# A change to a kernel

A Trainium2 kernel in raw Bass. Each change is traced through the code before it is run; then its result is given, and at the end why.

## The inputs

From the reference program:

~~~python
kernel_name = 'mk_gnn_preln_d2_gnn_r32_71ac7e'
~~~

The reference program's inputs, by name, type and shape:

~~~text
x: float32 [3125, 128]
src: int32 [53125]
dst: int32 [53125]
edge_attr_128: float32 [53125, 128]
L0_gnn_W1l: float32 [128, 128]
L0_gnn_b1: float32 [128]
L0_gnn_W1r: float32 [128, 128]
L0_gnn_W2l: float32 [128, 128]
L0_gnn_b2: float32 [128]
L0_gnn_W2r: float32 [128, 128]
L0_gnn_W3l: float32 [128, 128]
L0_gnn_b3: float32 [128]
L0_gnn_W3r: float32 [128, 128]
L1_gnn_We1: float32 [128, 128]
L1_gnn_be1: float32 [128]
L1_gnn_We2: float32 [128, 128]
L1_gnn_be2: float32 [128]
L1_gnn_Wu1: float32 [128, 128]
L1_gnn_bu1: float32 [128]
L1_gnn_Wu2: float32 [128, 128]
L1_gnn_bu2: float32 [128]
L1_gnn_eps: float32 [1]
~~~

## The kernel

This version passes the check below. Parts that the changes do not touch are left out, as marked.

~~~python
from contextlib import ExitStack
import numpy as np
import concourse.bass as bass
from concourse import mybir
ALU = mybir.AluOpType
# ... lines 6 to 11 stand in the diff
U8 = mybir.dt.uint8
F8 = mybir.dt.float8e4
P = 128
D = 128
BANK = 512
EPS_LN = 1e-5
ROUND = 12582912.0
UNIT = 2.0 ** -9
LAYERS = 3
SAGE = ("W1l", "W1r", "W2l", "W2r", "W3l", "W3r")
GINE = ("We1", "We2", "Wu1", "Wu2")
class Shapes:
    def __init__(self, n_nodes, n_edges):
        self.N, self.E = n_nodes, n_edges
        self.NP = 125
        self.NB = n_nodes // self.NP
        self.EP = 125
        self.TG = 5
        self.NG = n_edges // (self.EP * self.TG)
        self.NT = self.NG * self.TG
        assert self.NP * self.NB == n_nodes and self.NT * self.EP == n_edges and self.NG % 2 == 1
        self.CH = -(-n_nodes // BANK)
        self.NBC = 4
        self.NC = -(-self.NB // self.NBC)
# ... lines 36 to 41 left out
        self.FT = -(-n_edges // P)
# ... lines 43 to 55 left out
        self.DG = self.NT // self.DT
        self.GB = self.DG + 1
        self.DW = 20
        self.NX = 27
# ... lines 60 to 62 left out
    def cols(self, c):
        return c * self.NBC * self.NP, self.node_end[c]
    def tile(self, g):
        return min(g * self.FTG, self.FT - 1) if g < self.FG else self.FT
    def tiles(self, g):
        return self.tile(g + 1) - self.tile(g)
# ... lines 69 to 80 left out
    def pieces(self, g):
        lo, hi = self.window[g]
        return [(c, max(lo, self.cols(c)[0]), min(hi, self.node_end[c])) for c in range(self.NC)
                if max(lo, self.cols(c)[0]) < min(hi, self.node_end[c])]
    def blocks(self, c):
# ... lines 86 to 94 stand in the diff
        for c in range(s.NC):
            self.put("cent0", 8 + 2 * c, c)
            self.put("square0", 8 + 2 * c, c)
# ... lines 98 to 109 left out
        self.units = {}
        ends = self.dense(s)
        for n, e in enumerate(ends):
# ... lines 113 to 132 left out
            else:
# ... lines 134 to 137 left out
                self.put("std", o + 2, q)
                self.put("inv", o + 2, q)
                self.put("rows", o + 2, q)
# ... lines 141 to 148 stand in the diff
        return self.at.get((name, slot), [])
# ... lines 150 to 161 stand in the diff
            lo, hi = s.cols(n % s.NC)
            cost = (hi - lo) / (s.NBC * s.NP)
# ... lines 164 to 170 stand in the diff
                    budget += cost
                    self.units.setdefault(slot, []).append((n, b, i))
            ends.append(slot)
        return ends
RING = 10
# ... lines 176 to 182 stand in the diff
    v = base[:, offset:offset + n]
    if dt != U8:
        v = v.bitcast(dt)
    if len(dims) == 2:
        v = v.rearrange("p (a b) -> p a b", b=dims[1])
    if len(dims) == 3:
        v = v.rearrange("p (a b c) -> p a b c", b=dims[1], c=dims[2])
    return v, offset + -(-n // 32) * 32
def fast_path(nc, s, t, table, counts, inv, outT, spill):
    plan = Plan(s)
    NC, NB, NP, EP, GB, NT, N = s.NC, s.NB, s.NP, s.EP, s.GB, s.NT, s.N
# ... lines 194 to 206 stand in the diff
    TAKE, MIX, SUM, UP, ACTIVE, DOWN, ADD, STORE = 1, 2, 3, 3, 3, 4, 5, 9
    END = G + STORE + 1
    FLAG, KEEP = 12, 13
    with ExitStack() as ctx:
        k = {}
        def sb(name, shape, dt=F32):
# ... lines 213 to 247 stand in the diff
        firsts, o = carve(early, o, (2, NT), I32)
        quot, o = carve(early, o, (NT,), F32)
        tmp, o = carve(early, o, (3, NT), F32)
# ... lines 251 to 256 left out
        order_gt, o = carve(flat, o, (NT,), F32)
        viol, o = carve(flat, o, (4 * NT + 2 * G,), F32)
        bound, o = carve(flat, o, (2, G), F32)
# ... lines 260 to 268 stand in the diff
        place_i, place = sb("place_i", [P, 1], I32), sb("place", [P, 1])
        std0, shift0 = sb("std0", [P, NB]), sb("shift0", [P, NB])
        cinv, rstd = sb("cinv", [P, NB]), sb("rstd", [P, NB])
        sem = semaphores(nc, ctx, "f_")
# ... lines 273 to 278 left out
        onehots, nexts_in, summed, kept = sem("onehots"), sem("nexts_in"), sem("summed"), sem("kept")
        centred0, squared0, var0_ready, std0_ready, scaled0, normed0, hT_kept = (
            sem("centred0"), sem("squared0"), sem("var0_ready"), sem("std0_ready"), sem("scaled0"), sem("normed0"),
# ... lines 282 to 287 stand in the diff
                                                         sem("active"), sem("x2_ready"))
        joined, own_kept = sem("joined"), sem("own_kept")
        count_out = sem("count_out")
        count_in = [sem(f"count_in{i}") for i in range(2)]
        counted, clipped, rcnt_ready, inv_out = sem("counted"), sem("clipped"), sem("rcnt_ready"), sem("inv_out")
        rcnt_in = [sem(f"rcnt_in{i}") for i in range(2)]
# ... lines 294 to 300 stand in the diff
        ea_in = [sem(f"ea_in{i}") for i in range(EA)]
# ... lines 302 to 309 left out
        cleared, repeats = sem("cleared"), sem("repeats")
        def build_ps(g):
            return (g % KEPT) * BANK
        def dense_ps(n):
            return (3 + n % 2) * BANK
        O_PS, T_PS, COUNT_PS = 5 * BANK, 6 * BANK, 7 * BANK
# ... lines 316 to 321 left out
        def width(c):
            lo, hi = s.cols(c)
            return hi - lo
        def at(a, c):
            lo, hi = s.cols(c)
            return a[:, lo:hi]
        def h_rows(c):
            b = s.blocks(c)
            return x_rows[0:NP, b[0]:b[-1] + 1, :].rearrange("p b d -> p (b d)")
        def columns(a, c):
            b = s.blocks(c)
            return a[0:NP, b[0]:b[-1] + 1]
# ... lines 334 to 344 stand in the diff
            o = (ZS if g in s.picked else s.by_rows(g) % ZS) * BANK + j * D
            return ps[:, o:o + D]
# ... lines 347 to 349 left out
        def edge_columns(g):
            return t["edge_attr_T"][:, s.tile(g) * P:s.tile(g + 1) * P]
# ... lines 352 to 354 left out
        def node_ps(c, i):
            o = i * BANK if c == NC - 1 else (ZS + 1 + AG + i) * BANK
            return ps[:, o:o + width(c)]
# ... lines 358 to 364 stand in the diff
        def node_due(g, offset):
            return [c for c in range(NC) if s.node_group[c] + offset == g]
        block = ctx.enter_context(nc.Block())
        @block.sync
        def _(sp):
            sp.dma_start(src_idx[0:EP, 0:HEAD], t["src_pt"][:, 0:HEAD]).then_inc(idx_in, 16)
# ... lines 371 to 375 left out
            sp.dma_start(src_idx[0:EP, HEAD:NT], t["src_pt"][:, HEAD:NT]).then_inc(idx_rest, 16)
            for i in range(2):
                sp.dma_start(firsts[0:EP, i, HEAD:NT],
                             t["firsts"][i * NT + HEAD:(i + 1) * NT].partition_broadcast(EP)).then_inc(dst_rest, 16)
            sp.dma_start(dst_idx[0:EP, HEAD:NT], t["dst_pt"][:, HEAD:NT]).then_inc(dst_rest, 16)
# ... lines 381 to 402 left out
            for q in range(NC):
                lo, hi = s.cols(q)
                sp.wait_ge(kept, s.build_group[q] + 1)
                sp.dma_start(counts[:, lo:hi].rearrange("(a b) n -> a b n", a=1),
                             adj[P - 1:P, :, lo:hi]).then_inc(count_out, 16)
                sp.wait_ge(count_out, 16 * (q + 1))
                sp.dma_start(c25[0:NB, lo:hi], counts[:, lo:hi]).then_inc(count_in[q % 2], 16)
                if q >= DIRECT:
                    continue
                sp.wait_ge(rcnt_ready, q + 1)
                sp.dma_start(in_nodes(inv, q).rearrange("(b p) -> p b", p=NP), columns(cinv, q),
# ... lines 414 to 426 stand in the diff
                             ).then_inc(rows_out[c % 2], 16)
# ... lines 428 to 436 left out
            for g in range(END):
                if EA <= g < G:
                    sp.wait_ge(z_ready, g - EA + 1)
                    sp.dma_start(ea[:, g % EA, 0:s.tiles(g) * P], edge_columns(g)).then_inc(ea_in[g % EA], 16)
# ... lines 441 to 444 left out
                for c in node_due(g, STORE):
                    sp.wait_ge(node_added, c + 1)
                    sp.dma_start(at(outT, c), at(xT, c)).then_inc(stored, 16)
            sp.wait_ge(stored, 16 * NC)
        @block.gpsimd
        def _(pool):
# ... lines 451 to 456 stand in the diff
                               pattern=[[-1, P]], channel_multiplier=1).then_inc(eye, 1)
            pool.memset(unit[:, :], 1.0)
            pool.iota(place_i[:, :], pattern=[[0, 1]], base=CENTRE, channel_multiplier=1).then_inc(placed, 1)
# ... lines 460 to 463 left out
            pool.memset(lows[:, :, :, EVEN:P - 1], 0.0).then_inc(made, 1)
            pool.memset(lows[:, :, :, P - 1:P], 1.0).then_inc(made, 1)
# ... lines 466 to 479 stand in the diff
            for g in range(G):
                if g in s.picked:
                    continue
# ... lines 483 to 491 left out
        def _(dve):
            n = [0]
            def step(ins):
# ... lines 495 to 515 left out
            def invert0():
# ... lines 517 to 519 left out
                dve.scalar_tensor_tensor(out=shift0[0:NP, :], in0=ps[0:NP, MEAN0_PS:MEAN0_PS + NB], scalar=-1.0,
                                         in1=std0[0:NP, :],
                                         op0=ALU.mult, op1=ALU.mult).then_inc(scaled0, 1)
            def key_onehots(g):
                if g >= U - 1:
                    dve.wait_ge(summed, g - U + 2)
# ... lines 526 to 529 left out
                else:
# ... lines 531 to 534 left out
                    dve.tensor_scalar(lows[0:EP, slot, 1, 0:EVEN], iota[0:EP, 0:EVEN], low[0:EP, tt + 1:tt + 2],
                                      None, ALU.is_equal)
                dve.tensor_scalar(lows[0:EP, slot, 0, 0:EVEN], iota[0:EP, 0:EVEN], low[0:EP, tt:tt + 1],
# ... lines 538 to 548 stand in the diff
                dve.reciprocal(columns(rstd, c), columns(rstd, c)).then_inc(inverted, 1)
            def normalise0(c):
                for b in s.blocks(c):
# ... lines 552 to 555 left out
                    ins = dve.tensor_scalar(x_rows[0:NP, b, :], x_rows[0:NP, b, :], std0[0:NP, b:b + 1],
                                            shift0[0:NP, b:b + 1], ALU.mult, ALU.add)
                ins.then_inc(normed0, 1)
# ... lines 559 to 577 stand in the diff
                else:
                    inverse, sums = at(rcntT, q), ps[:, COUNT_PS:COUNT_PS + width(q)]
                dve.wait_ge(counted, q + 1)
                dve.tensor_scalar(inverse, sums, UNIT, None, ALU.max).then_inc(clipped, 1)
                dve.wait_ge(clipped, q + 1)
                dve.reciprocal(inverse, inverse).then_inc(rcnt_ready, 1)
            def mean_rows(i):
                c = i % NC
                dve.wait_ge(dense_done, i + 1)
# ... lines 587 to 591 left out
                if 2 <= i < NC + 2:
# ... lines 593 to 600 stand in the diff
                dve.wait_ge(mixed, i + 1)
                dve.tensor_tensor(work[:, i % 2, 0:width(c)], ps[:, O_PS:O_PS + width(c)], work[:, i % 2, 0:width(c)],
                                  ALU.add).then_inc(joined, 1)
            def keep_own(c):
# ... lines 605 to 609 left out
                dve.scalar_tensor_tensor(out=at(xT, c), in0=ps[:, O_PS:O_PS + width(c)], scalar=col["b3"][:, 0:1],
                                         in1=at(xT, c), op0=ALU.add, op1=ALU.add).then_inc(own_kept, 1)
            def add_residual(c):
                i = 2 * NC + c
                dve.wait_ge(agg_kept, i + 1)
                dve.wait_ge(own_kept, c + 1)
                dve.tensor_tensor(at(xT, c), at(xT, c), work[:, i % 2, 0:width(c)], ALU.add).then_inc(x2_ready, 1)
            def keep_rows(c):
                dve.wait_ge(rows_mixed, c + 1)
# ... lines 619 to 638 stand in the diff
            edge_keys(0, HEAD)
            dve.wait_ge(made, 3)
            for slot in range(plan.slots):
                for i in plan.due("nexts", slot):
# ... lines 643 to 648 stand in the diff
                for _ in plan.due("inv0", slot):
                    invert0()
                for c in plan.due("norm0", slot):
# ... lines 652 to 666 left out
                for c in plan.due("inv", slot):
# ... lines 668 to 675 stand in the diff
            dve.tensor_copy(be2parts[:, 0, :], be2[:, :]).then_inc(be2_ready, 1)
            dve.wait_ge(be2_ready, 3)
            dve.tensor_tensor(be2rest[:, :], be2[:, :], be2parts[:, 0, :], ALU.subtract).then_inc(be2_ready, 1)
# ... lines 679 to 681 left out
            dve.tensor_tensor(be2parts[:, 2, :], be2rest[:, :], be2parts[:, 1, :], ALU.subtract).then_inc(be2_ready, 1)
            def window_onehots(g):
                lo, hi = s.window[g]
# ... lines 685 to 722 left out
            DG = s.DG
# ... lines 724 to 751 left out
            def join_checks():
                dve.wait_ge(checked, 8 + len(small))
                dve.wait_ge(cleared, 1)
                dve.tensor_reduce(flag[0:1, 0:1], viol[0:1, 0:n_at[0]], AX.X, ALU.max).then_inc(flagged, 1)
# ... lines 756 to 759 left out
            def join_order():
                dve.wait_ge(flagged, 4)
# ... lines 762 to 768 stand in the diff
                dve.tensor_scalar(spill[0:1, 0:1], ps[0:1, 7 * BANK:7 * BANK + 1], 0.5, None,
# ... lines 770 to 816 left out
        @block.scalar
# ... lines 818 to 823 stand in the diff
                act.wait_ge(summed, g + 1)
                if g:
                    act.wait_ge(kept, g)
                act.copy(adj[:, :, bass.ds(base, s.DW)],
                         ps[:, build_ps(g):build_ps(g) + s.DW * NB].rearrange("p (w b) -> p b w", b=NB)
                         ).then_inc(kept, 1)
# ... lines 830 to 839 left out
            def square(c):
# ... lines 841 to 844 left out
                act.activation(late[:, c % 2, 0:width(c)], o, ACT.Square).then_inc(squared, 1)
                act.activation(at(hT, c), o, ACT.Relu).then_inc(normed, 1)
# ... lines 847 to 850 left out
            def split_high(j):
# ... lines 852 to 856 left out
                if l == 1:
                    act.wait_ge(lowest, NC)
# ... lines 859 to 870 stand in the diff
                act.activation(at(hT, c).rearrange("f (b p) -> f b p", p=NP),
                               ps[:, T_PS:T_PS + nb * D].rearrange("f (b p) -> f b p", p=D)[:, :, 0:NP], ACT.Relu
                               ).then_inc(hT_kept, 1)
            def activate(i):
# ... lines 875 to 877 left out
                if l == 0:
                    act.wait_ge(mixed, i + 1)
                    sums = ps[:, O_PS:O_PS + width(c)]
                else:
                    act.wait_ge(joined, i - NC + 1)
                    sums = work[:, i % 2, 0:width(c)]
                act.activation(at(hT, c), sums, ACT.Relu, bias=col[f"b{l + 1}"][:, 0:1]).then_inc(active, 1)
# ... lines 885 to 890 stand in the diff
                    square0(c)
                for c in plan.due("square", slot):
# ... lines 893 to 901 left out
                for c in plan.due("keep", slot):
# ... lines 903 to 909 stand in the diff
                    if c >= 2:
                        act.wait_ge(node_mixed, c - 1)
                    act.copy(aT[:, c % 2, 0:width(c)], agg_ps(c, *s.cols(c))).then_inc(taken, 1)
                for c in node_due(g, ACTIVE):
                    act.wait_ge(up_mixed, c + 1)
                    act.activation(at(hT, c), node_ps(c, 1), ACT.Gelu, bias=col["bu1"][:, 0:1]).then_inc(up_active, 1)
                if g < G:
                    w = s.tiles(g) * D
                    if g in s.picked:
                        act.wait_ge(z_ready, g + 1)
                        act.wait_ge(selected, NB * (s.picked.index(g) + 1))
# ... lines 921 to 928 left out
        def _(pe):
            pe.wait_ge(eye, 4)
            pe.wait_ge(made, 3)
            def sum_group(g):
                o, slot = build_ps(g), g % U
                if g >= KEPT:
                    pe.wait_ge(kept, g - KEPT + 1)
                pe.wait_ge(onehots, g + 1)
                wide = s.DW * NB if g == s.DG else s.A_COLS
                pe.matmul(ps[:, o:o + wide], lows[0:EP, slot, 0, :], keys[0:EP, slot, 0:wide], start=True,
# ... lines 939 to 945 stand in the diff
                                    keys[0:EP, slot, s.A_COLS:KEYS], start=False, stop=True, skip_group_check=True)
                ins.then_inc(summed, 1)
# ... lines 948 to 959 left out
            def variance0(c):
                lo, hi = s.cols(c)
# ... lines 962 to 972 left out
            def variance(c):
                lo, hi = s.cols(c)
# ... lines 975 to 979 left out
            def turn(j):
                l, c = j // NC, j % NC
                if l:
                    pe.wait_ge(active, j - NC + 1)
# ... lines 984 to 990 stand in the diff
                    if l:
# ... lines 992 to 997 left out
            def count(q):
                lo, hi = s.cols(q)
                pe.wait_ge(count_in[q % 2], 16 * (q // 2 + 1))
# ... lines 1001 to 1028 left out
            def mix_rows(c):
                pe.wait_ge(normed, c + 1)
                if c == 0:
                    pe.wait_ge(gine_in, 16 * len(GINE))
                    pe.wait_ge(kept, GB)
# ... lines 1034 to 1040 left out
            def dense_unit(i, b, p):
                l, c = i // NC, i % NC
                lo, hi = s.cols(c)
                if b == 0 and p == 0:
                    if i < NC:
                        pe.wait_ge(kept, s.build_group[c] + 1)
                    if i >= 2:
# ... lines 1048 to 1057 stand in the diff
                    sum_group(slot)
                for i, b, p in plan.units.get(slot, []):
# ... lines 1060 to 1076 left out
            def mix(g):
                pe.wait_ge(ea_in[g % EA], 16 * (g // EA + 1))
# ... lines 1079 to 1087 left out
            def take_sources(i, b):
                u, g = i * NB + b, s.picked[i]
                if b == 0:
                    if i:
                        pe.wait_ge(msg_ready, s.picked[i - 1] + 1)
                    else:
                        pe.wait_ge(lowest3, NC)
                        pe.wait_ge(rows_kept, NC)
# ... lines 1096 to 1102 stand in the diff
            def node_mix(c):
                lo, hi = s.cols(c)
# ... lines 1105 to 1116 left out
            def node_up(c):
                pe.wait_ge(node_summed, c + 1)
                pe.matmul(node_ps(c, 1), weights["Wu1"][:, :], at(uT, c), start=True, stop=True).then_inc(up_mixed, 1)
# ... lines 1120 to 1154 left out
    def sem(name):
        taken.append(nc.alloc_semaphore(prefix + name))
        return taken[-1]
# ... lines 1158 to 1164 left out
def layer_norm(nc, s, k, name):
    with ExitStack() as ctx:
        st = ctx.enter_context(nc.sbuf_tensor(name + "_st", [P, 4, s.NB], F32))
        sq = ctx.enter_context(nc.sbuf_tensor(name + "_sq", [P, s.NB, D], F32))
        sem = semaphores(nc, ctx, name)
# ... lines 1170 to 1177 left out
        def _(dve):
            n = [0]
            def step(ins):
# ... lines 1181 to 1194 left out
        def _(act):
            act.wait_ge(dn, 6)
            act.activation(st[0:s.NP, 0, :], st[0:s.NP, 3, :], ACT.Sqrt).then_inc(rt, 1)
def turn_rows(nc, s, k, table, weight, name):
    with ExitStack() as ctx:
        sem = semaphores(nc, ctx, name)
        turned, kept, mixed, out_ready, stored = sem("t"), sem("k"), sem("m"), sem("o"), sem("s")
# ... lines 1202 to 1206 left out
        def _(pe):
# ... lines 1208 to 1224 left out
        def _(dve):
# ... lines 1226 to 1239 left out
        def _(sp):
# ... lines 1241 to 1246 left out
def zero_sums(nc, s, k, n):
    with ExitStack() as ctx:
        block = ctx.enter_context(nc.Block())
        @block.tensor
        def _(pe):
# ... lines 1252 to 1254 left out
def take_sums(nc, s, k, first, n):
    with ExitStack() as ctx:
        block = ctx.enter_context(nc.Block())
        @block.vector
        def _(dve):
# ... lines 1260 to 1273 left out
def edge_pass(nc, s, t, k, table, kind, chunks, name):
# ... lines 1275 to 1281 left out
    with ExitStack() as ctx:
        def sb(n, shape, dt=F32):
            return ctx.enter_context(nc.sbuf_tensor(name + n, shape, dt))
        sem = semaphores(nc, ctx, name)
# ... lines 1286 to 1292 left out
        if gine:
            ea = sb("_ea", [P, 2, s.TG * s.EP])
            pre = sb("_pre", [P, R, D])
            msg = sb("_msg", [P, R, D])
            ea_in = [sem(f"_ea_in{h}") for h in range(2)]
            z_ready, pre_ready, msg_ready = sem("_z_ready"), sem("_pre_ready"), sem("_msg_ready")
        def z_ps(j):
            return k["ps"][0:s.EP, (6 + j % Z) * BANK:(6 + j % Z) * BANK + D]
        block = ctx.enter_context(nc.Block())
        if kind != "count":
            @block.gpsimd
            def _(pool):
                def step(i, j):
# ... lines 1306 to 1312 left out
        if gine:
            @block.sync
            def _(sp):
# ... lines 1316 to 1324 left out
        def _(dve):
# ... lines 1326 to 1329 left out
                dve.tensor_copy(slot_idx[0:s.EP, 0:LEAD], k["src_idx"][0:s.EP, 0:LEAD]).then_inc(slot_ready, LEAD)
            def step(i, j):
# ... lines 1332 to 1335 left out
                    ins = dve.tensor_scalar(onehot[0:s.EP, c * BANK:c * BANK + w], k["iota"][0:s.EP, 0:w],
                                            float((first + c) * BANK), dst[0:s.EP, bass.ds(tt, 1)],
                                            ALU.add, ALU.is_equal)
# ... lines 1339 to 1350 left out
        if gine:
            @block.scalar
            def _(act):
                act.sem_inc(msg_ready, R)
                def step(i, j):
# ... lines 1356 to 1361 left out
        def _(pe):
# ... lines 1363 to 1372 left out
            def step(i, j):
# ... lines 1374 to 1395 left out
def take_counts(nc, s, k):
    with ExitStack() as ctx:
# ... lines 1398 to 1400 left out
        def _(dve):
# ... lines 1402 to 1407 left out
def sage_nodes(nc, s, k, table, layer):
    last = layer == 3
    with ExitStack() as ctx:
        sem = semaphores(nc, ctx, f"nodes{layer}_")
# ... lines 1412 to 1416 left out
        def cols(name, c):
            return k[name][:, c * BANK:c * BANK + chunk(s, c)]
        @block.vector
        def _(dve):
# ... lines 1421 to 1428 left out
        def _(pe):
# ... lines 1430 to 1439 left out
        def _(act):
# ... lines 1441 to 1444 left out
        if not last:
            @block.sync
            def _(sp):
# ... lines 1448 to 1450 left out
def residual(nc, s, k):
    with ExitStack() as ctx:
        block = ctx.enter_context(nc.Block())
        @block.vector
        def _(dve):
            dve.tensor_tensor(k["x"][0:s.NP, :], k["x"][0:s.NP, :], k["hn"][0:s.NP, :], ALU.add)
def gine_nodes(nc, s, k, outT):
    with ExitStack() as ctx:
        sem = semaphores(nc, ctx, "gine_nodes_")
# ... lines 1460 to 1465 left out
        def cols(name, c):
            return k[name][:, c * BANK:c * BANK + chunk(s, c)]
        @block.vector
        def _(dve):
            for c in range(s.CH):
                dve.wait_ge(msg_mixed, c + 1)
                dve.scalar_tensor_tensor(out=cols("rcntT", c), in0=cols("hT", c), scalar=k["eps1"][:, 0:1],
                                         in1=cols("ps", c), op0=ALU.mult, op1=ALU.add).then_inc(u_ready, 1)
# ... lines 1474 to 1485 left out
        def _(pe):
# ... lines 1487 to 1507 left out
        def _(act):
# ... lines 1509 to 1512 left out
        def _(sp):
# ... lines 1514 to 1516 left out
def load_general(nc, s, t, k):
    names = ([(n, "L0_gnn_" + n + "T") for n in SAGE] + [(n, "L1_gnn_" + n) for n in GINE])
    with ExitStack() as ctx:
        sem = semaphores(nc, ctx)
# ... lines 1521 to 1525 left out
        def _(sp):
# ... lines 1527 to 1541 left out
        def _(pool):
# ... lines 1543 to 1549 left out
            pool.tensor_copy(k["iota"][:, :], iota_i[:, :])
        @block.vector
        def _(dve):
# ... lines 1553 to 1556 left out
def general_path(nc, s, t, table, outT):
    with ExitStack() as ctx:
# ... lines 1559 to 1562 left out
        k["ps"] = ctx.enter_context(nc.psum_tensor("ps", [P, 8 * BANK], F32))
        tensors(ident=([P, P], F32), hn=([P, s.NB * D], F32), eps1=([P, 1], F32), ones=([P, P], F32),
                src_idx=([P, s.NT + RING], I32), dst_abs=([P, s.NT], F32), iota=([P, BANK], F32),
# ... lines 1566 to 1605 left out
    ea = a.pop("edge_attr_128")
    tiles = np.arange(dst.size // 125)
# ... lines 1608 to 1638 left out
~~~

## The check

Each version is built for the chip and then run in the instruction-level simulator with its race detector on. The run must end, and the outputs must be finite and agree with the reference within bounds. A version can fail by a data race, a semaphore race, a deadlock, NaN or inf, wrong values, a read of memory that it has not written, or a refusal by the build. The simulator fills memory that was never written with NaN and refuses most reads of bytes that still belong to an earlier tile.

## Change 1, to the kernel above

~~~diff
--- before.py
+++ after.py
@@ -6,6 +6,7 @@
 ACT = mybir.ActivationFunctionType
 AX = mybir.AxisListType
 F32 = mybir.dt.float32
+F32R = mybir.dt.float32r
 BF16 = mybir.dt.bfloat16
 I32 = mybir.dt.int32
 F16 = mybir.dt.float16
@@ -86,9 +87,9 @@
         return range(c * self.NBC, min(self.NB, (c + 1) * self.NBC))
 class Plan:
     LEAD = 5
-    PARTS = 3
+    PARTS = (3, 2, 2)
     RATE = 2.3
-    AFTER = 9
+    AFTER = 8
     def __init__(self, s):
         self.GB = s.GB
         self.at = {}
@@ -141,8 +142,14 @@
                 self.put("rows_add", o + 2, q)
                 self.put("split", o + 2, q)
         self.slots = 1 + max(slot for _, slot in self.at)
+        self.after = min(slot for slot, units in self.units.items() if units[-1][0] >= s.NC)
         for g in range(0, s.GB, s.NX):
             self.put("nexts", max(0, g - 6), g // s.NX)
+        for slot, units in self.units.items():
+            for n, b, i in units:
+                if n >= s.NC and i == 0:
+                    assert slot >= s.GB
+                    self.put("expand", slot - 1, (n, b))
     def put(self, name, slot, i):
         self.at.setdefault((name, slot), []).append(i)
     def due(self, name, slot):
@@ -150,12 +157,9 @@
     def dve(self, slot):
         return min(slot + self.LEAD, max(slot, self.GB))
     def turn(self, slot, k):
-        later = slot + 6 if slot < self.GB else slot
         self.put("turn", slot, k)
         self.put("high", slot, k)
         self.put("rest", self.dve(slot), k)
-        self.put("mid", later, k)
-        self.put("low", self.dve(later), k)
     def dense(self, s):
         ends, slot, budget = [], 0, 0.0
         for n in range(LAYERS * s.NC):
@@ -164,7 +168,7 @@
             if n < s.NC:
                 slot, budget = (slot, budget) if slot > s.build_group[n] + 1 else (s.build_group[n] + 2, 0.0)
             for b in range(s.NB):
-                for i in range(self.PARTS):
+                for i in range(self.PARTS[n // s.NC]):
                     while budget >= (self.RATE if slot < s.GB else self.AFTER):
                         budget -= self.RATE if slot < s.GB else self.AFTER
                         slot += 1
@@ -176,7 +180,7 @@
 SB_RING = 5
 PS_RING = 2
 def carve(base, offset, dims, dt):
-    size = {F32: 4, I32: 4, F16: 2, BF16: 2, U8: 1}[dt]
+    size = {F32: 4, F32R: 4, I32: 4, F16: 2, BF16: 2, U8: 1}[dt]
     n = size
     for d in dims:
         n *= d
@@ -194,13 +198,14 @@
     T, G, W, FT = s.FTG, s.FG, s.W, s.FT
     U, KEPT = 5, 3
     EVEN = NP + NP % 2
-    CALM = GB + 8
+    CALM = [plan.after + 4 + 2 * c for c in range(NC)]
     KEYS = s.A_COLS + s.DW * NB - s.B_FROM
     CHUNK = s.NBC * NP
     HALF = 3 * s.NBC
     DIRECT = s.NC - 2
     HEAD = s.DT * s.NX
     EA, RW, ZS, PR, MS, OH, AG = 5, 6, 3, 3, 5, 5, 2
+    WIDE, NEXTS = 5, 3
     AHEAD, OH_AHEAD = 2, 2
     SELECT = 12
     CENTRE = NP * NB // 2
@@ -213,35 +218,53 @@
             k[name] = ctx.enter_context(nc.sbuf_tensor("f_" + name, shape, dt))
             return k[name]
         ps = ctx.enter_context(nc.psum_tensor("f_ps", [P, 8 * BANK], F32))
+        def slab(name, size):
+            base = -(-nc.sbuf_base // 32) * 32
+            sb(name, [P, size], U8)
+            assert nc.sbuf_base >= base + size
+            return base
+        def placed_at(name, shape, dt, offset):
+            k[name] = nc.alloc_sbuf_tensor_at("f_" + name, shape, dt, offset=offset)
+            return k[name]
         ident, mean, cent = sb("ident", [P, P]), sb("mean", [P, P]), sb("cent", [P, P])
         weights = {n: sb(n, [P, D]) for n in SAGE + GINE}
         col = {n: sb(n, [P, 1]) for n in ("b1", "b2", "b3", "bu1", "bu2", "eps1", "epsln")}
         be1, unit = sb("be1", [P, D]), sb("unit", [P, 1])
         be2, be2rest, be2parts = sb("be2", [P, D]), sb("be2rest", [P, D]), sb("be2parts", [P, 3, D], BF16)
         ones = sb("ones", [P, P], BF16)
-        src_idx = sb("src_idx", [P, NT], I32)
-        table_idx = sb("table_idx", [P, FT], I32)
         group_ends = sb("group_ends", [1, 2, G], I32)
         first, last = sb("first", [1, NT], I32), sb("last", [1, NT], I32)
-        key, low = sb("key", [P, NT]), sb("low", [P, NT])
         dst_abs = sb("dst_abs", [P, FT])
-        next_key = sb("next_key", [P, NT], F16)
+        by_edge = sb("by_edge", [P, 6080], U8)[:, :]
+        key, o = carve(by_edge, 0, (NT,), F32)
+        low, o = carve(by_edge, o, (NT,), F32)
+        src_idx, o = carve(by_edge, o, (NT,), I32)
+        next_key, _ = carve(by_edge, o, (NT,), F16)
+        late, o = carve(by_edge, 0, (2, CHUNK), F32)
+        table_idx, _ = carve(by_edge, o, (FT,), I32)
         iota = sb("iota", [P, CHUNK], F16)
         xT, hT, rcntT = sb("xT", [P, N]), sb("hT", [P, N]), sb("rcntT", [P, N])
-        parts = sb("parts", [P, 2 * 3, NB, D], BF16)
+        PAIR = 2 * NB * D * 4
+        second, third = slab("second", PAIR), slab("third", PAIR)
+        pair = [None, placed_at("pair2", [P, 2, NB, D], F32R, second), placed_at("pair3", [P, 2, NB, D], F32R, third)]
+        x_rows = placed_at("x_rows", [P, NB, D], F32, second)
+        parts3 = placed_at("parts3", [P, 3, NB, D], BF16, second)
+        rest3 = placed_at("rest3", [P, 2, s.NBC * D], F32, second + 3 * NB * D * 2)
+        parts1 = placed_at("parts1", [P, 3, NB, D], BF16, third)
+        rest1 = placed_at("rest1", [P, 2, s.NBC * D], F32, third + 3 * NB * D * 2)
         work = sb("work", [P, 2, CHUNK])
-        rest = sb("rest", [P, 2, s.NBC * D])
         c25 = sb("c25", [P, N], U8)
-        flag = sb("flag", [P, 4])
+        flag, worst = sb("flag", [P, 4]), sb("worst", [P, 8])
         adj = sb("adj", [P, NB, -(-(N + s.DW) // 4) * 4], U8)
         flat = adj[:, :, :].rearrange("p b n -> p (b n)")
-        region = sb("region", [P, 19968], U8)[:, :]
+        by_slot = slab("region", 14336)
+        region = k["region"][:, :]
+        wide = placed_at("wide", [P, WIDE, CHUNK], F32R, by_slot)
         keys, o = carve(region, 0, (U, KEYS), F16)
         lows, o = carve(region, o, (U, s.DT, P), F16)
-        nexts, o = carve(region, o, (s.DG, NB), F16)
+        nexts, o = carve(region, o, (NEXTS * s.NX, NB), F16)
         iota_i, _ = carve(region, 0, (CHUNK,), I32)
         ea, o = carve(region, 0, (EA, T * P), F32)
-        late, o = carve(region, o, (2, CHUNK), F32)
         grows, o = carve(region, o, (2, s.NBC * D), F32)
         early = rcntT[:, :].bitcast(U8)
         dst_idx, o = carve(early, 0, (NT,), I32)
@@ -260,9 +283,7 @@
         rstdT, o = carve(flat, o, (N,), F32)
         dst_tile, o = carve(flat, o, (FT,), I32)
         uT = rcntT
-        x_rows = parts[:, 3:6, :, :].rearrange("p a b d -> p (a b d)")[:, 0:2 * NB * D].bitcast(F32).rearrange(
-            "p (b d) -> p b d", d=D)
-        spare = parts[:, 0:3, :, :].rearrange("p a b d -> p (a b d)")
+        spare = parts1[:, :, :, :].rearrange("p a b d -> p (a b d)")
         select = spare[:, 0:SELECT * T * P].rearrange("p (a n) -> p a n", n=T * P)
         src_rows = spare[:, SELECT * T * P:(SELECT + 4) * T * P].bitcast(I32).rearrange("p (a n) -> p a n", n=T * P)
         offset = spare[:, (SELECT + 4) * T * P:(SELECT + 6) * T * P].bitcast(F16).rearrange("p (a n) -> p a n", n=T * P)
@@ -282,6 +303,8 @@
             sem("hT_kept"))
         centred, squared, var_ready, std_ready, inverted, normed = (
             sem("centred"), sem("squared"), sem("var_ready"), sem("std_ready"), sem("inverted"), sem("normed"))
+        widened = [sem("widened_dve"), sem("widened_act"), sem("widened_pool")]
+        margin, spent = sem("margin"), sem("spent")
         turned, high, rest_ready, mid, lowest = (sem("turned"), sem("high"), sem("rest_ready"), sem("mid"),
                                                  sem("lowest"))
         dense_done, agg_kept, mixed, active, x2_ready = (sem("dense_done"), sem("agg_kept"), sem("mixed"),
@@ -294,7 +317,7 @@
         rstd_out, rstd_in, h_scaled = sem("rstd_out"), sem("rstd_in"), sem("h_scaled")
         rows_mixed, rows_kept = sem("rows_mixed"), sem("rows_kept")
         rows_out = [sem(f"rows_out{i}") for i in range(2)]
-        high3, rest3, mid3, lowest3 = sem("high3"), sem("rest3"), sem("mid3"), sem("lowest3")
+        high3, rest3_ready, mid3, lowest3 = sem("high3"), sem("rest3_ready"), sem("mid3"), sem("lowest3")
         placed, offset_ready, select_ready, selected = (sem("placed"), sem("offset_ready"), sem("select_ready"),
                                                         sem("selected"))
         src_in = [sem(f"src_in{i}") for i in range(2)]
@@ -334,11 +357,31 @@
         def in_nodes(a, c):
             lo, hi = s.cols(c)
             return a[lo:hi]
-        def part(l, i, c):
+        def part(of, i, c):
             b = s.blocks(c)
-            return parts[0:NP, (l % 2) * 3 + i, b[0]:b[-1] + 1, :].rearrange("p b d -> p (b d)")
+            return of[0:NP, i, b[0]:b[-1] + 1, :].rearrange("p b d -> p (b d)")
         def rest_rows(j):
-            return rest[0:NP, j % 2, 0:len(s.blocks(j % NC)) * D]
+            return rest1[0:NP, j % 2, 0:len(s.blocks(j % NC)) * D]
+        ON_DVE, ON_ACT, ON_POOL = range(3)
+        TURNS = (ON_DVE, ON_ACT, ON_DVE, ON_ACT, ON_POOL)
+        def owner(u):
+            return TURNS[u % WIDE]
+        def wide_count(u):
+            return sum(owner(v) == owner(u) for v in range(u + 1))
+        def wide_tile(u):
+            return wide[0:NP, u % WIDE, 0:streamed((u // NB) % NC)]
+        def bytes_of(u):
+            lo = s.cols((u // NB) % NC)[0]
+            return adj[0:NP, u % NB, lo:lo + streamed((u // NB) % NC)]
+        def wait_spent(engine, u):
+            if u % NB == NB - 1:
+                engine.wait_ge(dense_done, NC + u // NB + 1)
+            else:
+                engine.wait_ge(spent, u + 1 - u // NB)
+        def streamed(c):
+            return width(c) + width(c) % 2
+        def ordinal(n, b):
+            return (n - NC) * NB + b
         def t_rows(c):
             return ps[0:NP, T_PS:T_PS + len(s.blocks(c)) * D]
         def z_ps(g, j):
@@ -358,7 +401,7 @@
         def grow_rows(c):
             return grows[0:NP, c % 2, 0:len(s.blocks(c)) * D]
         def rest3_rows(c):
-            return rest[0:NP, c % 2, 0:len(s.blocks(c)) * D]
+            return rest3[0:NP, c % 2, 0:len(s.blocks(c)) * D]
         def src_columns(i):
             g = s.picked[i]
             return t["src_row"][s.tile(g) * P:s.tile(g + 1) * P].partition_broadcast(P)
@@ -414,13 +457,15 @@
                              allow_slow_non_contiguous=True).then_inc(inv_out, 16)
                 sp.wait_ge(inv_out, 16 * (q + 1))
                 sp.dma_start(at(rcntT, q), in_nodes(inv, q).partition_broadcast(P)).then_inc(rcnt_in[q % 2], 16)
+            sp.wait_ge(summed, GB)
             sp.dma_start(table_idx[:, :], t["src_tiles"]).then_inc(tile_in, 16)
             sp.dma_start(group_ends[:, :, :].rearrange("a b g -> a (b g)"), t["group_ends"]).then_inc(tile_in, 16)
-            sp.wait_ge(summed, GB)
-            for g in range(EA):
-                sp.dma_start(ea[:, g, 0:s.tiles(g) * P], edge_columns(g)).then_inc(ea_in[g], 16)
             for c in range(NC):
                 b = s.blocks(c)
+                if c == NC - 1:
+                    sp.wait_ge(dense_done, LAYERS * NC)
+                    for g in range(EA):
+                        sp.dma_start(ea[:, g, 0:s.tiles(g) * P], edge_columns(g)).then_inc(ea_in[g], 16)
                 sp.wait_ge(rows_kept, c + 1)
                 sp.dma_start(table[b[0] * NP:(b[-1] + 1) * NP, :].rearrange("(b p) d -> p b d", p=NP),
                              grows[0:NP, c % 2, 0:len(b) * D].rearrange("p (b d) -> p b d", d=D)
@@ -451,6 +496,7 @@
             pool.iota(iota_i[:, :], pattern=[[1, CHUNK]], base=0, channel_multiplier=0).then_inc(chain, 1)
             pool.memset(ident[:, :], 0.0).then_inc(chain, 1)
             pool.memset(mean[:, :], 1.0 / D).then_inc(chain, 1)
+            pool.memset(adj[:, :, N:N + 2], 0).then_inc(margin, 1)
             pool.wait_ge(chain, 3)
             pool.tensor_copy(iota[:, :], iota_i[:, :]).then_inc(made, 1)
             pool.affine_select(out=ident[:, :], in_=ident[:, :], compare_op=ALU.not_equal, fill=1.0, base=0,
@@ -466,14 +512,33 @@
             pool.wait_ge(eye, 2)
             pool.tensor_tensor(cent[:, :], ident[:, :], mean[:, :], ALU.subtract).then_inc(eye, 1)
             pool.memset(ones[:, :], 1.0).then_inc(eye, 1)
-            for c in range(NC):
-                part3 = [part(1, i, c) for i in range(3)]
-                pool.wait_ge(high3, c + 1)
-                pool.tensor_tensor(rest3_rows(c), grow_rows(c), part3[0], ALU.subtract).then_inc(rest3, 1)
-                pool.wait_ge(rest3, c + 1)
-                pool.tensor_copy(part3[1], rest3_rows(c)).then_inc(mid3, 1)
-                pool.wait_ge(mid3, c + 1)
-                pool.tensor_tensor(part3[2], rest3_rows(c), part3[1], ALU.subtract).then_inc(lowest3, 1)
+            def split3(c, step):
+                part3 = [part(parts3, i, c) for i in range(3)]
+                if step == 0:
+                    pool.wait_ge(high3, c + 1)
+                    pool.tensor_tensor(rest3_rows(c), grow_rows(c), part3[0], ALU.subtract).then_inc(rest3_ready, 1)
+                elif step == 1:
+                    pool.wait_ge(rest3_ready, c + 1)
+                    pool.tensor_copy(part3[1], rest3_rows(c)).then_inc(mid3, 1)
+                else:
+                    pool.wait_ge(mid3, c + 1)
+                    pool.tensor_tensor(part3[2], rest3_rows(c), part3[1], ALU.subtract).then_inc(lowest3, 1)
+            pool.wait_ge(summed, GB)
+            pool.wait_ge(kept, GB)
+            for n in range(NC, LAYERS * NC):
+                c = n - 2 * NC - 1
+                for b in range(NB):
+                    u = ordinal(n, b)
+                    if owner(u) != ON_POOL:
+                        continue
+                    if u >= WIDE:
+                        wait_spent(pool, u - WIDE)
+                    pool.tensor_copy(wide_tile(u), bytes_of(u)).then_inc(widened[ON_POOL], 1)
+                    if 0 <= c < NC - 2 and b // WIDE < 3:
+                        split3(c, b // WIDE)
+            for c in range(NC - 2, NC):
+                for step in range(3):
+                    split3(c, step)
             pool.wait_ge(rows_out[0], 16 * ((NC + 1) // 2))
             pool.wait_ge(rows_out[1], 16 * (NC // 2))
             pool.wait_ge(tile_in, 32)
@@ -538,11 +603,13 @@
                                   None, ALU.is_equal).then_inc(onehots, 1)
             def next_onehots(i):
                 a, b = i * s.NX, min(s.DG, (i + 1) * s.NX)
-                wide = [EP, b - a, NB]
+                at_row, shape = (i % NEXTS) * s.NX, [EP, b - a, NB]
+                if i >= NEXTS:
+                    dve.wait_ge(summed, (i - NEXTS + 1) * s.NX + 1)
                 dve.tensor_tensor(
-                    nexts[0:EP, a:b, :],
-                    iota[0:EP, 0:NB].rearrange("p (a b) -> p a b", a=1).to_broadcast(wide),
-                    next_key[0:EP, 2 * a + 1:2 * b:2].rearrange("p (g a) -> p g a", a=1).to_broadcast(wide),
+                    nexts[0:EP, at_row:at_row + b - a, :],
+                    iota[0:EP, 0:NB].rearrange("p (a b) -> p a b", a=1).to_broadcast(shape),
+                    next_key[0:EP, 2 * a + 1:2 * b:2].rearrange("p (g a) -> p g a", a=1).to_broadcast(shape),
                     ALU.is_equal).then_inc(nexts_in, 1)
             def invert(c):
                 dve.wait_ge(std_ready, c + 1)
@@ -559,19 +626,27 @@
             def split_rest(j):
                 l, c = j // NC, j % NC
                 dve.wait_ge(high, j + 1)
-                if j >= 2:
-                    dve.wait_ge(mid, j - 1)
-                    dve.wait_ge(lowest, j - 1)
                 if l == 0:
+                    if j >= 2:
+                        dve.wait_ge(mid, j - 1)
+                        dve.wait_ge(lowest, j - 1)
                     dve.wait_ge(normed0, c + 1)
-                    dve.scalar_tensor_tensor(out=rest_rows(j), in0=h_rows(c), scalar=0.0, in1=part(0, 0, c), op0=ALU.max,
-                                             op1=ALU.subtract).then_inc(rest_ready, 1)
+                    dve.scalar_tensor_tensor(out=rest_rows(j), in0=h_rows(c), scalar=0.0, in1=part(parts1, 0, c),
+                                             op0=ALU.max, op1=ALU.subtract).then_inc(rest_ready, 1)
                 else:
-                    dve.tensor_tensor(rest_rows(j), t_rows(c), part(l, 0, c), ALU.subtract).then_inc(rest_ready, 1)
+                    dve.tensor_tensor(part(pair[l], 1, c), t_rows(c), part(pair[l], 0, c).bitcast(F32),
+                                      ALU.subtract).then_inc(lowest, 1)
             def split_low(j):
-                l, c = j // NC, j % NC
                 dve.wait_ge(mid, j + 1)
-                dve.tensor_tensor(part(l, 2, c), rest_rows(j), part(l, 1, c), ALU.subtract).then_inc(lowest, 1)
+                dve.tensor_tensor(part(parts1, 2, j), rest_rows(j), part(parts1, 1, j), ALU.subtract
+                                  ).then_inc(lowest, 1)
+            def widen_dve(u):
+                if u == 0:
+                    dve.wait_ge(summed, GB)
+                    dve.wait_ge(kept, GB)
+                if u >= WIDE:
+                    wait_spent(dve, u - WIDE)
+                dve.tensor_copy(wide_tile(u), bytes_of(u)).then_inc(widened[ON_DVE], 1)
             def reciprocal_counts(q):
                 if q < DIRECT:
                     inverse, sums = columns(cinv, q), columns(ps[:, COUNT_PS:COUNT_PS + NB], q)
@@ -593,8 +668,12 @@
                     dve.wait_ge(mixed, i - 1)
                 elif NC + 2 <= i < 2 * NC + 2:
                     dve.wait_ge(active, i - 1)
-                dve.tensor_tensor(work[:, i % 2, 0:width(c)], ps[:, dense_ps(i):dense_ps(i) + width(c)], at(rcntT, c),
-                                  ALU.mult).then_inc(agg_kept, 1)
+                sums = ps[:, dense_ps(i):dense_ps(i) + width(c)]
+                if i < NC:
+                    dve.tensor_tensor(work[:, i % 2, 0:width(c)], sums, at(rcntT, c), ALU.mult).then_inc(agg_kept, 1)
+                else:
+                    dve.scalar_tensor_tensor(out=work[:, i % 2, 0:width(c)], in0=sums, scalar=UNIT, in1=at(rcntT, c),
+                                             op0=ALU.mult, op1=ALU.mult).then_inc(agg_kept, 1)
             def join_own(i):
                 c = i % NC
                 dve.wait_ge(agg_kept, i + 1)
@@ -619,20 +698,23 @@
                 dve.wait_ge(inverted, c + 1)
                 if c >= 2:
                     dve.wait_ge(rows_out[c % 2], 16 * (c // 2))
-                    dve.wait_ge(rest3, c - 1)
+                    dve.wait_ge(rest3_ready, c - 1)
                 for i, b in enumerate(s.blocks(c)):
                     ins = dve.scalar_tensor_tensor(
                         out=grows[0:NP, c % 2, i * D:(i + 1) * D],
                         in0=ps[0:NP, rows_ps(c) + i * D:rows_ps(c) + (i + 1) * D], scalar=rstd[0:NP, b:b + 1],
                         in1=be1[0:NP, :], op0=ALU.mult, op1=ALU.add)
                 ins.then_inc(rows_kept, 1)
-            def check_repeats():
-                dve.memset(flag[:, :], 0.0).then_inc(cleared, 1)
+            def check_repeats(c):
+                if c == 0:
+                    dve.memset(flag[:, :], 0.0).then_inc(cleared, 1)
+                dve.wait_ge(count_in[c % 2], 16 * (c // 2 + 1))
+                dve.tensor_reduce(worst[0:NB, c:c + 1], at(c25[0:NB, :], c), AX.X, ALU.max).then_inc(repeats, 1)
+            def join_repeats():
                 dve.wait_ge(cleared, 1)
-                dve.wait_ge(count_in[0], 16 * ((NC + 1) // 2))
-                dve.wait_ge(count_in[1], 16 * (NC // 2))
-                dve.tensor_reduce(flag[0:NB, 2:3], c25[0:NB, :], AX.X, ALU.max).then_inc(repeats, 1)
-                dve.wait_ge(repeats, 1)
+                dve.wait_ge(repeats, NC)
+                dve.tensor_reduce(flag[0:NB, 2:3], worst[0:NB, 0:NC], AX.X, ALU.max).then_inc(repeats, 1)
+                dve.wait_ge(repeats, NC + 1)
                 dve.tensor_scalar(flag[0:NB, 2:3], flag[0:NB, 2:3], 15.5, None, ALU.is_gt).then_inc(repeats, 1)
             dve.memset(c25[:, :], 0).then_inc(blank, 1)
             dve.wait_ge(idx_in, 16)
@@ -643,6 +725,9 @@
                     next_onehots(i)
                 if slot < GB:
                     key_onehots(slot)
+                for n, b in plan.due("expand", slot):
+                    if owner(ordinal(n, b)) == ON_DVE:
+                        widen_dve(ordinal(n, b))
                 if slot == 4:
                     dve.wait_ge(idx_rest, 16)
                     edge_keys(HEAD, NT)
@@ -668,8 +753,10 @@
                     invert(c)
                 for c in plan.due("rows_add", slot):
                     keep_rows(c)
-                if slot == CALM:
-                    check_repeats()
+                if slot in CALM:
+                    check_repeats(CALM.index(slot))
+                if slot == CALM[-1] + 1:
+                    join_repeats()
             dve.tensor_scalar(col["eps1"][:, :], col["eps1"][:, :], 1.0, None, ALU.add).then_inc(be2_ready, 1)
             dve.tensor_scalar(be2[:, :], be2[:, :], 1.0 / UNIT, None, ALU.mult).then_inc(be2_ready, 1)
             dve.wait_ge(be2_ready, 2)
@@ -762,7 +849,7 @@
                 dve.tensor_reduce(flag[0:EP, 1:2], order_gt[0:EP, :], AX.X, ALU.max).then_inc(flagged, 1)
             def join_all():
                 dve.wait_ge(flagged, 5)
-                dve.wait_ge(repeats, 2)
+                dve.wait_ge(repeats, NC + 2)
                 dve.tensor_reduce(flag[:, 3:4], flag[:, 0:3], AX.X, ALU.max).then_inc(flagged, 1)
             def keep_flag():
                 dve.wait_ge(flagged, 7)
@@ -818,6 +905,7 @@
         def _(act):
             act.wait_ge(first_in, 16)
             act.wait_ge(eye, 4)
+            act.wait_ge(margin, 1)
             def keep_block(g):
                 tt = g * s.DT
                 base = act.value_load(first[0:1, tt:tt + 1], min_val=0, max_val=N - 1)
@@ -859,12 +947,19 @@
                 if l == 2:
                     act.wait_ge(dense_done, NC)
                 if l == 0:
-                    act.activation(part(0, 0, c), h_rows(c), ACT.Relu).then_inc(high, 1)
+                    act.activation(part(parts1, 0, c), h_rows(c), ACT.Relu).then_inc(high, 1)
                 else:
-                    act.copy(part(l, 0, c), t_rows(c)).then_inc(high, 1)
+                    act.copy(part(pair[l], 0, c), t_rows(c)).then_inc(high, 1)
             def split_mid(j):
                 act.wait_ge(rest_ready, j + 1)
-                act.copy(part(j // NC, 1, j % NC), rest_rows(j)).then_inc(mid, 1)
+                act.copy(part(parts1, 1, j), rest_rows(j)).then_inc(mid, 1)
+            def widen_act(u):
+                if u < WIDE:
+                    act.wait_ge(summed, GB)
+                    act.wait_ge(kept, GB)
+                else:
+                    wait_spent(act, u - WIDE)
+                act.copy(wide_tile(u), bytes_of(u)).then_inc(widened[ON_ACT], 1)
             def keep_turned(c):
                 nb = len(s.blocks(c))
                 act.wait_ge(turned, c + 1)
@@ -885,6 +980,9 @@
             for slot in range(plan.slots):
                 if slot < GB:
                     keep_block(slot)
+                for n, b in plan.due("expand", slot):
+                    if owner(ordinal(n, b)) == ON_ACT:
+                        widen_act(ordinal(n, b))
                 for _ in plan.due("std0", slot):
                     root0()
                 for c in plan.due("square0", slot):
@@ -903,7 +1001,7 @@
                     keep_turned(c)
                 for c in plan.due("split", slot):
                     act.wait_ge(rows_kept, c + 1)
-                    act.copy(part(1, 0, c), grow_rows(c)).then_inc(high3, 1)
+                    act.copy(part(parts3, 0, c), grow_rows(c)).then_inc(high3, 1)
             for g in range(END):
                 for c in node_due(g, TAKE):
                     act.wait_ge(agg_done, s.node_group[c] + 1)
@@ -939,7 +1037,7 @@
                           stop=g == 0, skip_group_check=True)
                 if g:
                     pe.wait_ge(nexts_in, (g - 1) // s.NX + 1)
-                    ins = pe.matmul(ps[:, o:o + NB], lows[0:EP, (g - 1) % U, 1, :], nexts[0:EP, g - 1, :], start=False,
+                    ins = pe.matmul(ps[:, o:o + NB], lows[0:EP, (g - 1) % U, 1, :], nexts[0:EP, (g - 1) % (NEXTS * s.NX), :], start=False,
                                     stop=False, skip_group_check=True)
                 if g < s.DG:
                     ins = pe.matmul(ps[:, o + s.B_FROM:o + s.DW * NB], lows[0:EP, slot, 1, :],
@@ -984,7 +1082,7 @@
                 else:
                     pe.wait_ge(normed0, c + 1)
                 if j > NC:
-                    pe.wait_ge(rest_ready, j)
+                    pe.wait_ge(lowest, j)
                 elif j:
                     pe.wait_ge(hT_kept, j)
                 for i, b in enumerate(s.blocks(c)):
@@ -1048,10 +1146,19 @@
                         pe.wait_ge(agg_kept, i - 1)
                 if c == 0 and b % s.NBC == 0 and p == 0:
                     pe.wait_ge(lowest, l * NC + b // s.NBC + 1)
-                ins = pe.matmul(ps[:, dense_ps(i):dense_ps(i) + width(c)], parts[0:NP, (l % 2) * 3 + p, b, :],
-                                adj[0:NP, b, lo:hi].bitcast(F8), start=b == 0 and p == 0,
-                                stop=b == NB - 1 and p == 2)
-                if b == NB - 1 and p == 2:
+                if l == 0:
+                    ins = pe.matmul(ps[:, dense_ps(i):dense_ps(i) + width(c)], parts1[0:NP, p, b, :],
+                                    adj[0:NP, b, lo:hi].bitcast(F8), start=b == 0 and p == 0,
+                                    stop=b == NB - 1 and p == plan.PARTS[0] - 1)
+                else:
+                    u = ordinal(i, b)
+                    if p == 0:
+                        pe.wait_ge(widened[owner(u)], wide_count(u))
+                    ins = pe.matmul(ps[:, dense_ps(i):dense_ps(i) + streamed(c)], pair[l][0:NP, p, b, :], wide_tile(u),
+                                    start=b == 0 and p == 0, stop=b == NB - 1 and p == 1)
+                    if p == 1 and b < NB - 1:
+                        ins.then_inc(spent, 1)
+                if b == NB - 1 and p == plan.PARTS[l] - 1:
                     ins.then_inc(dense_done, 1)
             for slot in range(plan.slots):
                 if slot < GB:
@@ -1096,7 +1203,7 @@
                 pe.wait_ge(select_ready, u + 1)
                 for j in range(T):
                     for p in range(3):
-                        ins = pe.matmul(z_ps(g, j), select[0:NP, u % SELECT, j * P:(j + 1) * P], parts[0:NP, 3 + p, b, :],
+                        ins = pe.matmul(z_ps(g, j), select[0:NP, u % SELECT, j * P:(j + 1) * P], parts3[0:NP, p, b, :],
                                         start=b == 0 and j == 0 and p == 0, stop=b == NB - 1 and p == 2,
                                         skip_group_check=True)
                 ins.then_inc(selected, 1)
~~~

### Trace

1. The hunks in order.
- `F32R` is added. `PARTS = (3, 2, 2)`, `AFTER = 8`. `plan.after` and an "expand" list at `slot - 1` are new; the "mid"/"low" puts leave `turn`.
- `carve` gains F32R. `CALM` becomes a list. `WIDE, NEXTS = 5, 3`.
- Buffers: `key`, `low`, `src_idx`, `next_key` share `by_edge` with `late`, `table_idx`. `pair`, `x_rows`, `parts1`, `parts3`, `rest1`, `rest3` lie in two slabs. `wide` lies over `region`, and `nexts` becomes a ring.
- Semaphores: `widened[3]`, `margin`, `spent`, `rest3_ready`.
- sync: `table_idx` and `ea` loads move. gpsimd: `adj` margin memset, widening, `split3` interleaved with it.
- vector: ring index in `next_onehots`, new `split_rest`, `widen_dve`, UNIT in `mean_rows`, repeats per chunk.
- scalar: `margin` wait, `widen_act`, F32R copies. tensor: two-part F32R matmul for layers 2 and 3.

2. Sizes. `DW * NB` columns fit one 512-column bank, so NB is at most 25; NB = 25 gives NC = 7, CHUNK = 500 and a last chunk of 125 columns. This agrees with `wait_spent`, the five-way `TURNS` and `PAIR` = 2·25·128·4 = 25600 bytes. `parts3` takes 19200 bytes and `rest3` 4096 after it, 23296 in total, inside the slab. `wide` is 5·500·4 = 10000 bytes. With T = 4, `ea` takes 10240 and `grows` 4096, which is exactly 14336, so `grows` clears `wide`. Closed.

3. Are the odd columns written? `streamed(6)` is 126, which reads column N of `adj`. `pool.memset(adj[:, :, N:N + 2], 0)` writes it, ACT waits `margin` before any `keep_block`, and every widening engine waits `kept` GB. The output is 126 fp32 columns, within one bank. Closed.

4. Does the scale hold? `inverse` is 1/max(count·UNIT, UNIT). Layer 1 sums carry UNIT through the fp8 subnormals. Widened bytes are whole counts, and `mean_rows` multiplies by UNIT for `i >= NC`. The two agree.

5. Are the counts right? For u = 0, `spent` must be 1. For u = 24 the wait is `dense_done` NC + 1. For u = 25 it is 25 + 1 - 1 = 25, and 24 + 1 increments have come. For u = 49 it is `dense_done` NC + 2. Each ring slot keeps one owner, since `u % WIDE` decides it, so `wide_count(u)` counts one engine only. Closed.

6. `ea` overlays `wide`; `sp.wait_ge(dense_done, LAYERS * NC)` precedes its first load. `nexts` row `(g-1) % 81` is rewritten after `summed >= (i-2)*27 + 1`. Trip i = 3 waits for 28, which means groups 0 to 27 are summed; group 27 reads row 26, the last row to be overwritten. Closed.

7. Can the widening ring stall an engine on itself? DVE and ACT expand at `slot - 1`, so a full-width slot asks for `spent` of units in that same earlier slot, where PE runs dense units before its other duties. The narrow chunk packs about 16 blocks in one slot, so DVE at slot S-1 waits for PE in slot S. That is harmful if a PE duty of S-1 needs a DVE duty of S-1. The offsets of those duties are left out, so this stays open.

8. Pool has a tighter coupling. Its loop is `pool.tensor_copy(wide_tile(u), bytes_of(u))` and then `split3(c, b // WIDE)` with `c = n - 2 * NC - 1`. At n = 14 (layer 3, chunk 0), c = -1. At n = 15, c = 0; Pool owns b = 4, 9, 14, 19, 24, since u % 5 = 4. After b = 4 it runs `split3(0, 0)`, whose first line is `pool.wait_ge(high3, c + 1)`, that is `high3 >= 1`. The next widening by Pool, b = 9, stands behind that wait in the Pool stream.

9. Who raises `high3`? ACT's "split" for chunk 0, after `act.wait_ge(rows_kept, c + 1)`. `rows_kept` comes from DVE's `keep_rows(0)`, after `rows_mixed`, which PE's `mix_rows(0)` raises. The plan has `self.put("rows", o + 2, q)`, with "rows_add" and "split" also at o + 2. So PE must reach slot o + 2 before Pool may widen b = 9 of n = 15.

10. Where does PE need b = 9? `dense_unit` has `pe.wait_ge(widened[owner(u)], wide_count(u))`, which stops PE until Pool has widened it. Let e be `ends[14]` with budget r after the last unit. Unit (15, 9, p = 0) is unit index 18 of n = 15 at cost 1 each, so its slot is e + floor((r + 18)/8): e + 2 for r below 6, else e + 3. A full chunk adds 50, which is 2 mod 8, so over n = 14 to 18 the residue runs through several values and some chunk has r below 6. If chunk 6 starts at GB + 1 with budget 0, it ends at GB + 3 with 2.75; adding 300, 12.5 and 50 gives r = 5.25 at GB + 48, so b = 9 falls in GB + 50 = e + 2.

11. Does `mix_rows(0)` come earlier on PE? Within a slot PE runs `sum_group`, then the dense units, and only then the other duties. `mix_rows` must therefore sit in slot e + 1 or before, which asks for o of at most e - 1. The definition of `o` is left out. Yet mean, residual, centring, squares and variance of chunk 0 all need the sums that end in slot e. An o at or after e is the natural reading, and with it "rows" stands at e + 2 or later, behind unit b = 9.

12. Then the cycle is: PE at b = 9 waits `widened[ON_POOL]`; Pool waits `high3`; ACT waits `rows_kept`; DVE waits `rows_mixed`; PE would raise that only after b = 9. The ring cannot help, since PE is stopped in program order. DVE and ACT also stop at `wait_spent` for the tiles beyond b = 9, if nothing stops them before. The passing code ran `split3` with no dense work behind it in the Pool stream, so there PE never waited for Pool here.

13. Remaining places. `late` over `key` and `low` rests on onehots being built before the squares of layer 3. `x_rows` under `pair2` is guarded by the layer order: layer 2 split copies write the bytes after layer 1 reads, where the `turn` waits are partly left out. `parts3` overwrites `pair2` after layer 2 is done, since `rows_kept` of chunk 0 follows layer 3 sums. The F32R operands are both F32R, and the high part is subtracted through `bitcast(F32)`, so the second part holds the remainder. The Trainium skill gives no rule that refuses this (TensorE page: moving operand up to 128×512 for all dtypes).

14. Weighing: the ring counts, scale and sizes close. The lag of one chunk in `c = n - 2 * NC - 1` leaves PE about two slots between the end of a chunk and its own need of Pool, while the chain to `high3` runs through PE duties at o + 2. The forecast is a deadlock in layer 3, with the unseen value of `o` as the remaining doubt.

Verdict before the run: it deadlocks (chance of passing: 27 in 100).

### Result

The version deadlocked.

~~~text
DeadlockException: Deadlock detected!
simulate(): machine quiescent with 50 timeline(s) still parked — deadlock:
  core 0 I-11795: parked on SemWait { wait: SyncWait { sync_type: semaphore, id: 136, ant_name: Some("f_widened_pool"), wait_mode: sem_ge_imm, wait_value: Some(42), wait_reg: None }, receive_overhead_ns: 29 }
  core 0 I-148: parked on SemWait { wait: SyncWait { sync_type: semaphore, id: 164, ant_name: Some("f_rows_kept"), wait_mode: sem_ge_imm, wait_value: Some(1), wait_reg: None }, receive_overhead_ns: 0 }
  core 0 I-3308: parked on SemWait { wait: SyncWait { sync_type: semaphore, id: 131, ant_name: Some("f_std_ready"), wait_mode: sem_ge_imm, wait_value: Some(1), wait_reg: None }, receive_overhead_ns: 7 }
  core 0 I-520: parked on SemWait { wait: SyncWait { sync_type: semaphore, id: 167, ant_name: Some("f_high3"), wait_mode: sem_ge_imm, wait_value: Some(1), wait_reg: None }, receive_overhead_ns: 35 }
[cut]
~~~

## Trying a fix

Steps 8 to 12 found it: `f_widened_pool` 42 is u = 209, n = 15, b = 9, and `f_high3`, `f_rows_kept` and `f_std_ready` at 1 are chunk 0's chain; the message is cut. One repair is to lag `split3` further, yet its first step must precede `keep_rows(c + 2)`.

~~~diff
--- before.py
+++ after.py
@@ -527,5 +527,5 @@
             pool.wait_ge(kept, GB)
             for n in range(NC, LAYERS * NC):
-                c = n - 2 * NC - 1
+                c = n - 2 * NC - 2
                 for b in range(NB):
                     u = ordinal(n, b)
~~~

Chunk 0 is now split in n = 16, about six slots later, when its rows should be mixed. `keep_rows(c + 2)` needs `rest3_ready` c + 1, raised after b = 4 of n = 16 + c, before that chunk's sums end. Chunks 0 to 4 end exactly at n = 20. The narrow last chunk, unseen plan offsets and later overlays of buffers remain risks, as that part never ran; the margin on both sides outweighs them. Chance of passing: 70 in 100.

The patched version passed the check.

The run confirms that `c = n - 2 * NC - 2` cures the deadlock for this plan, and that the narrow chunk's splits and the later overlays pass; it was not run on a chip. The first `high3` wait now stands between b = 4 and b = 9 of n = 16. The patch gives up one chunk of the lead that `split3` had over `keep_rows(c + 2)`. How much margin is left rests on the left-out `o`.

## Why change 1 failed

The rule comes from the code's program order and the message: no engine may wait, directly or through other engines, for work which another engine issues only after it has passed a wait on a later instruction of the first engine. Before the change Pool widened nothing, so no dense unit waited for a tile that stood behind a `high3` wait in the Pool stream. The order is static, so a fixed lag cures this plan by margin. A chip would hang too: each engine runs its own stream and meets the others only through semaphores.

The trace in hindsight. The forecast was right. Steps 8 to 10 decided it; step 10's sums (GB + 3 with 2.75, then GB + 48 with 5.25, b = 9 at e + 2) recount correctly from its assumed start of chunk 6; the kernel's own start differs, and b = 9 is still at e + 2. Step 12 is false in "DVE waits `rows_mixed`": DVE stands earlier, at `invert(0)`, on `std_ready >= 1`. Its "DVE and ACT also stop at `wait_spent`" does not hold for either, and its "ACT waits `rows_kept`" is false: ACT raises `std_ready` in `root(0)`, which comes before its `rows_kept` wait. Step 11 guessed the left-out `o`; the result settles that chunk 0's norm chain was not finished before b = 9. NB = 25 in step 2 was inferred and fits the 42; T = 4 was assumed. Step 7's doubt about a DVE or ACT ring stall is not what halted this run, and the patched version passes with that ring unchanged.

To carry over. When work that waits on a cross-engine chain shares a stream with work that feeds another engine, find the next item that stream must supply and check that the chain finishes without any engine having to pass its wait for that item.
